# A change to a kernel

A Trainium2 kernel in raw Bass. Each change is traced through the code before it is run; then its result is given, and at the end why.

## The inputs

The reference program's inputs, by name, type and shape:

~~~text
x: float32 [3125, 64]
src: int32 [100000]
dst: int32 [100000]
edge_attr_32: float32 [100000, 32]
L0_gnn_u: float32 [64, 32]
L0_gnn_W1: float32 [160, 32]
L0_gnn_b1: float32 [32]
L0_gnn_W2: float32 [32, 32]
L0_gnn_b2: float32 [32]
L0_gnn_W3: float32 [32, 32]
L0_gnn_b3: float32 [32]
L0_gnn_W4: float32 [160, 32]
L0_gnn_b4: float32 [32]
L0_gnn_W5: float32 [32, 32]
L0_gnn_b5: float32 [32]
L0_gnn_W6: float32 [32, 64]
L0_gnn_b6: float32 [64]
L1_gnn_Wq0: float32 [64, 64]
L1_gnn_bq0: float32 [64]
L1_gnn_Wk0: float32 [64, 64]
L1_gnn_bk0: float32 [64]
L1_gnn_Wv0: float32 [64, 64]
L1_gnn_bv0: float32 [64]
L1_gnn_Ws0: float32 [64, 64]
L1_gnn_bs0: float32 [64]
L1_gnn_ln0_g: float32 [64]
L1_gnn_ln0_b: float32 [64]
L1_gnn_Wq: float32 [3, 64, 64]
L1_gnn_bq: float32 [3, 64]
L1_gnn_Wk: float32 [3, 64, 64]
L1_gnn_bk: float32 [3, 64]
L1_gnn_Wv: float32 [3, 64, 64]
L1_gnn_bv: float32 [3, 64]
L1_gnn_Ws: float32 [3, 64, 64]
L1_gnn_bs: float32 [3, 64]
L1_gnn_ln_g: float32 [3, 64]
L1_gnn_ln_b: float32 [3, 64]
L2_gnn_W1: float32 [4, 4]
L2_gnn_W2: float32 [16, 16]
L2_gnn_epsilons: float32 [4]
L2_gnn_mlp1_w: float32 [16, 128]
L2_gnn_mlp1_b: float32 [16]
L2_gnn_mlp2_w: float32 [6, 16]
L2_gnn_mlp2_b: float32 [6]
L3_gnn_attn_w: float32 [128, 1]
L3_gnn_lin_w: float32 [64, 128]
L3_gnn_lin_b: float32 [64]
~~~

## The kernel

This version passes the check below. Parts that the changes do not touch are left out, as marked.

~~~python
from contextlib import ExitStack, contextmanager
import numpy as np
import concourse.bass as bass
from concourse import mybir
from concourse.alu_op_type import AluOpType as ALU
F32 = mybir.dt.float32
I32 = mybir.dt.int32
U32 = mybir.dt.uint32
BF16 = mybir.dt.bfloat16
ACT = mybir.ActivationFunctionType
AX = mybir.AxisListType
ds = bass.ds
P = 128
N = 3125
F = 64
M = 32
NC = -(-N // P)
NP = NC * P
# ... lines 19 to 24 left out
EP = 4 * QE
T = EP // P
QT = T // 4
ST = BLK // P
PAD_NODE = N
ND5 = 5
HI = 25
XW = 126
LOW = 128
# ... lines 34 to 37 left out
PB = 8
# ... lines 39 to 43 left out
LN_EPS = 1e-5
assert ND * DB >= N and EP >= E and ND * DB <= NP
assert HI * LOW == NP and IT >= WIN + T2 - 1 and IT % P == 0 and CB % 2 == 0 and CB <= NB
class Steps:
    def __init__(self, eng, sem, base=0):
        self.eng, self.sem, self.base, self.n = eng, sem, base, 0
    def mark(self, ins):
        ins.then_inc(self.sem, 1)
        self.n += 1
    def do(self, ins):
        self.mark(ins)
        self.eng.wait_ge(self.sem, self.base + self.n)
class Phase:
    def __init__(self, nc, ctx, name):
        self.nc, self.ctx, self.name = nc, ctx, name
        self.sems = []
    def sb(self, name, shape, dt=F32):
        return self.ctx.enter_context(self.nc.sbuf_tensor(f"{self.name}_{name}", shape, dt))
    def ps(self, name, shape, dt=F32):
        return self.ctx.enter_context(self.nc.psum_tensor(f"{self.name}_{name}", shape, dt))
    def sem(self, name):
        self.sems.append(self.nc.alloc_semaphore(f"{self.name}_{name}"))
        return self.sems[-1]
# ... lines 67 to 71 left out
        ph = Phase(nc, ctx, name)
# ... lines 73 to 75 left out
def chunked(dram, lo=0, hi=NP):
# ... lines 77 to 79 left out
def row(vec):
    return vec.rearrange("(o n) -> o n", o=1)
# ... lines 82 to 121 left out
        cleared, loaded, projected = (ph.sem(n) for n in ("cleared", "loaded", "projected"))
        last_in, zeroed, got_rows, idx_ready, copied = (ph.sem(n) for n in ("last_in", "zeroed", "got_rows", "idx_ready", "copied"))
        stored, dv, po, first_ready, spread = (ph.sem(n) for n in ("stored", "dv", "po", "first_ready", "spread"))
# ... lines 125 to 286 left out
            s.do(dve.tensor_scalar(keep["last"][:, :], keep["last"][:, :], -1.0, None, ALU.add))
# ... lines 288 to 290 left out
            s.do(dve.tensor_tensor(bound_tile[:, 0, :], keep["first"][:, :], away[:, :], ALU.subtract))
            s.do(dve.tensor_tensor(bound_tile[:, 0, :], bound_tile[:, 0, :], has[:, :], ALU.mult))
            dve.tensor_tensor(keep["first_idx"][:, :], bound_tile[:, 0, :], away[:, :], ALU.add).then_inc(first_ready, 1)
def message_phase(nc, io, dram, keep):
    with phase(nc, "ms") as ph:
# ... lines 296 to 308 left out
        sums = [ph.sb(f"sums{u}", [ND5 * HI, 4 * PB, LOW]) for u in range(2)]
        fold = ph.sb("fold", [ND5 * HI, HI])
# ... lines 311 to 323 left out
        wz, weights, staged, generated, binned, evicted, folded = (ph.sem(n) for n in (
            "wz", "weights", "staged", "generated", "binned", "evicted", "folded"))
        multiplied, mm1, mm2, mm3, act1, act2, act3 = (ph.sem(n) for n in ("multiplied", "mm1", "mm2", "mm3", "act1", "act2", "act3"))
        scanned, turned, masked, turned_out = (ph.sem(n) for n in ("scanned", "turned", "masked", "turned_out"))
        out_st = [ph.sem(f"out_st{u}") for u in range(2)]
        dv, ds0, rows_turned, spread, added = (ph.sem(n) for n in ("dv", "ds0", "rows_turned", "spread", "added"))
        cont_st = [ph.sem(f"cont_st{u}") for u in range(2)]
        sums_st = [ph.sem(f"sums_st{u}") for u in range(2)]
        rows_in = [ph.sem(f"rows_in{u}") for u in range(2)]
        attr_in = [ph.sem(f"attr_in{u}") for u in range(2)]
        seq_in = [ph.sem(f"seq_in{u}") for u in range(2)]
        got = [[ph.sem(f"got{u}_{i}") for i in range(ST)] for u in range(2)]
# ... lines 336 to 346 left out
        def loop(eng, body):
            with eng.Fori(0, CB // 2) as it:
                body(it, True, False)
            for it in range(CB // 2, NB // 2):
                body(it, False, it == NB // 2 - 1)
        @block.sync
        def _(sp):
            sp.wait_ge(wz, 1)
            k = 0
            for q in range(4):
                lo = M * q
# ... lines 358 to 377 left out
            with sp.Fori(0, CB // 2):
                for u in range(2):
# ... lines 380 to 384 left out
                    n_out, first = sp.snap(banks), sp.snap(step)
# ... lines 386 to 402 left out
        def _(pool):
            turn = pool.alloc_register("block_turn")
# ... lines 405 to 407 left out
            def body(it):
                for u in range(2):
                    pool.reg_add(turn, turn, 1)
                    now = pool.snap(turn)
                    pool.wait_ge(wz, 1)
                    pool.wait_ge(staged, now)
                    pool.wait_ge(mm1, now)
                    for i in range(ST):
                        for q in range(4):
                            if q == 3 and type(it) is int and (it * 2 + u) * ST + i >= REAL:
                                continue
                            pool.indirect_dma_start(
                                got_s[u][:, i, q, :], None, dram["table_src"],
                                bass.IndirectOffsetOnAxis(st_src[u][:, i, q:q + 1].bitcast(U32), 0)).then_inc(got[u][i], 16)
# ... lines 422 to 426 left out
        def _(dve):
# ... lines 428 to 441 left out
            def stage(b, u):
                dve.tensor_copy(st_src[u][:, :, :].rearrange("p i q -> p q i"),
                                keep["src"][:, :].rearrange("p (q t) -> p q t", q=4)[:, :, ds(b * ST, ST)]).then_inc(staged, 1)
# ... lines 445 to 487 left out
            def body(it, counting, last):
# ... lines 489 to 511 left out
            s.do(dve.tensor_reduce(fold[:, :], keep["ident"][0:ND5 * HI, 0:ND5 * HI].rearrange("p (d h) -> p h d", h=HI), AX.X, ALU.add))
# ... lines 513 to 515 left out
        def _(pe):
# ... lines 517 to 524 left out
            def counts(b, k):
# ... lines 526 to 537 left out
            def body(it, counting, last):
# ... lines 539 to 573 left out
        def _(act):
# ... lines 575 to 578 left out
            def body(it):
# ... lines 580 to 607 left out
def norm_scratch(ph, mid=None, square=None):
    w = {k: ph.sb(f"ln_{k}", [P, NC]) for k in ("mean", "var", "dev", "rstd")}
    w["mid"] = ph.sb("ln_mid", [P, NC, F]) if mid is None else mid
    w["square"] = ph.sb("ln_square", [P, NC, F]) if square is None else square
    w["has_var"], w["has_dev"] = ph.sem("ln_has_var"), ph.sem("ln_has_dev")
    return w
def norm_vector(dve, s, w, k, x, out):
    s.do(dve.tensor_reduce(w["mean"][:, :], x, AX.X, ALU.add))
    s.do(dve.tensor_scalar(w["mean"][:, :], w["mean"][:, :], 1.0 / F, None, ALU.mult))
    s.do(dve.tensor_tensor(w["mid"][:, :, :], x, spread(w["mean"][:, :]), ALU.subtract))
    s.do(dve.tensor_tensor(w["square"][:, :, :], w["mid"][:, :, :], w["mid"][:, :, :], ALU.mult))
    s.do(dve.tensor_reduce(w["var"][:, :], w["square"][:, :, :], AX.X, ALU.add))
    dve.tensor_scalar(w["var"][:, :], w["var"][:, :], 1.0 / F, LN_EPS, ALU.mult, ALU.add).then_inc(w["has_var"], 1)
    dve.wait_ge(w["has_dev"], k)
    s.do(dve.reciprocal(w["rstd"][:, :], w["dev"][:, :]))
    s.mark(dve.tensor_tensor(out, w["mid"][:, :, :], spread(w["rstd"][:, :]), ALU.mult))
def norm_scalar(act, w, k):
    act.wait_ge(w["has_var"], k)
    act.activation(w["dev"][:, :], w["var"][:, :], ACT.Sqrt).then_inc(w["has_dev"], 1)
def node_phase(nc, io, dram, keep):
    with phase(nc, "nd") as ph:
# ... lines 629 to 635 left out
        catT = ph.sb("catT", [P, NP])
        w4, w4u = ph.sb("w4", [P, M]), ph.sb("w4u", [M, M])
        w5, w6 = ph.sb("w5", [M, M]), ph.sb("w6", [M + 1, F])
        u0, b4, b5 = ph.sb("u0", [M, 1]), ph.sb("b4", [M, 1]), ph.sb("b5", [M, 1])
        b4u = ph.sb("b4u", [M, 1])
        a4, a5 = ph.sb("a4", [M, NP]), ph.sb("a5", [M + 1, NP])
        res = ph.sb("res", [P, NC, F])
# ... lines 643 to 650 stand in the diff
        def _(sp):
            for q, e in enumerate(ends):
                sp.dma_start(edge_rows[:, q, :], dram["runs"][e:e + 1, :].to_broadcast([P, 2 * M])).then_inc(rows_in, 16)
# ... lines 654 to 656 left out
            sp.dma_start(w5[:, :], io["L0_gnn_W5"]).then_inc(loaded, 16)
            sp.dma_start(w6[0:M, :], io["L0_gnn_W6"]).then_inc(loaded, 16)
            sp.dma_start(w6[M:M + 1, :], row(io["L0_gnn_b6"])).then_inc(loaded, 16)
# ... lines 660 to 665 stand in the diff
                pool.indirect_dma_start(runs[:, c, :], None, dram["runs"],
                                        bass.IndirectOffsetOnAxis(keep["last_idx"][:, c:c + 1].bitcast(U32), 0)).then_inc(got, 16)
        @block.vector
        def _(dve):
            s = Steps(dve, dv)
            s.mark(dve.memset(a5[M:M + 1, :], 1.0))
            for q, e in enumerate(ends):
                s.do(dve.tensor_scalar(across[:, q, :], keep["first"][:, :], float(e), None, ALU.is_le))
                s.do(dve.scalar_tensor_tensor(across[:, q, :], keep["last"][:, :], float(e), across[:, q, :],
# ... lines 675 to 680 left out
            dve.wait_ge(rows_in, 48)
            dve.wait_ge(got, 16 * NC)
# ... lines 683 to 690 left out
            dve.tensor_tensor(cat[:, :, F + M:P], runs[:, :, M:2 * M], spread(has[:, :], M), ALU.mult).then_inc(joined, 1)
# ... lines 692 to 701 left out
        def _(pe):
# ... lines 703 to 708 left out
            def product(weight, of, rows_, m):
# ... lines 710 to 712 left out
                ins.then_inc(mm, 1)
            pe.wait_ge(copied, 2)
            product(w4[:, :], catT, P, M)
            pe.wait_ge(acted, 1)
            product(w5[:, :], a4, M, M)
            pe.wait_ge(acted, 2)
            for c in range(NC):
                ins = pe.matmul(pt[:, F * c:F * c + F], a5[:, P * c:P * c + P], w6[:, :], start=True, stop=True)
            ins.then_inc(mm, 1)
        @block.scalar
        def _(act):
            act.wait_ge(copied, 2)
            act.wait_ge(mm, 2)
            act.activation(a4[:, :], pt[0:M, 0:NP], ACT.Relu, bias=b4u[:, 0:1]).then_inc(acted, 1)
            act.wait_ge(dv, 1)
            act.wait_ge(mm, 3)
            act.activation(a5[0:M, :], pt[0:M, 0:NP], ACT.Relu, bias=b5[:, 0:1]).then_inc(acted, 1)
            norm_scalar(act, w, 1)
SW = 512
NG = -(-NC // 4)
BLOCKS = [(SW * b, min(SW, N - SW * b)) for b in range(-(-N // SW))]
PAIRS = [(2 * SW * b, min(2 * SW, N - 2 * SW * b)) for b in range(-(-N // (2 * SW)))]
NS = len(PAIRS)
GROUPS = [[(k, min(P, N - P * k)) for k in range(4 * g, min(4 * g + 4, NC))] for g in range(NG)]
HALVES = [(0, 3 * SW), (3 * SW, N)]
# ... lines 738 to 744 stand in the diff
        assert unroll % ring == 0 and unroll % buffers == 0 and unroll <= 4
        self.logs_d = dram["logs"].rearrange("(c p) s -> c p s", p=P)
        self.logs = [ph.sb(f"logs{k}", [P, NP]) for k in range(buffers)]
# ... lines 748 to 756 stand in the diff
        self.flat = self.pa[:, :, :].rearrange("p b n -> p (b n)")
        self.logs_in = [ph.sem(f"logs_in{k}") for k in range(buffers)]
        if counts:
            self.tiny = ph.sb("tiny", [P, 1])
            self.before = [ph.sb(f"before{u}", [P, NP]) for u in range(2)]
            self.prefix_d = dram["prefix"]
            self.counted, self.logged, self.evened = (ph.sem(n) for n in ("counted", "logged", "evened"))
            self.upto_in = [ph.sem(f"upto_in{k}") for k in range(buffers)]
            self.before_in = [ph.sem(f"before_in{u}") for u in range(2)]
            self.stored = [ph.sem(f"stored{k}") for k in range(buffers)]
        self.ready, self.peaked, self.negated, self.exped, self.turned_es, self.even, self.odd, self.weighed, self.summed = (
            ph.sem(n) for n in ("ready", "peaked", "negated", "exped", "turned_es", "even", "odd", "weighed", "summed"))
        self.folded = ph.sem("folded")
    def loop(self, eng, body):
        if self.counts:
            for c in range(NC):
                body(c, c)
            return
        turns = (NC - self.ahead) // self.unroll
        with eng.Fori(0, turns) as it:
            for i in range(self.unroll):
                body(it * self.unroll + i, i)
        for c in range(turns * self.unroll, NC):
            body(c, c)
    def has(self, c):
        return type(c) is not int or c < NC
    def load(self, sp):
# ... lines 784 to 796 left out
        def again(k):
            sp.reg_add(used, used, NS)
            sp.reg_add(done, done, 1)
            n_used, n_done = sp.snap(used), sp.snap(done)
            sp.wait_ge(self.ready, 1)
            sp.wait_ge(self.peaked, n_used)
            sp.dma_start(self.logs[k][:, 0:N], self.logs_d[n_done + (n - 1)]).then_inc(self.logs_in[k], 16)
        with sp.Fori(0, (NC - n) // n):
            for k in range(n):
                again(k)
# ... lines 807 to 813 stand in the diff
                pool.wait_ge(self.peaked, (c - self.buffers + 1) * NS)
                pool.wait_ge(self.stored[k], 16 * (c // self.buffers))
            pool.indirect_dma_start(self.logs[k][:, :], None, self.prefix_d,
                                    bass.IndirectOffsetOnAxis(upto[:, c:c + 1].bitcast(U32), 0)).then_inc(self.upto_in[k], 16)
            if c >= 2:
                pool.wait_ge(self.counted, c - 1)
            pool.indirect_dma_start(self.before[c % 2][:, :], None, self.prefix_d,
# ... lines 821 to 826 stand in the diff
        logs = self.logs[c % self.buffers]
        dve.tensor_tensor(logs[:, 0:N], logs[:, 0:N], self.before[c % 2][:, 0:N], ALU.subtract).then_inc(self.counted, 1)
    def scalar_logs(self, act, c):
        act.wait_ge(self.counted, c + 1)
        for lo, hi in HALVES:
            part = self.logs[c % self.buffers][:, lo:hi]
            act.activation(part, part, ACT.Ln, bias=self.tiny[:, 0:1], scale=float(np.e)).then_inc(self.logged, 1)
    def vector_logs(self, dve, c, h):
        dve.wait_ge(self.logged, c * 2 + h + 1)
        part = self.logs[c % self.buffers][:, HALVES[h][0]:HALVES[h][1]]
        dve.scalar_tensor_tensor(part, part, OFF, part, ALU.mult, ALU.min).then_inc(self.evened, 1)
    def turn(self, pe, ident, c, i, g):
        if g in (0, 3):
            pe.wait_ge(self.exped, c * 2 + (2 if g else 1))
# ... lines 841 to 843 left out
    def apply(self, pe, c, i, w):
        if w == 0:
            pe.wait_ge(self.summed, c + 1)
        if w == NG - 1:
            pe.reg_add(self.evens, self.evens, len(self.by_scalar))
            n = pe.snap(self.evens)
            pe.wait_ge(self.ready, 1)
            pe.wait_ge(self.even, n)
        elif w in self.by_vector:
# ... lines 853 to 855 left out
        for k, m in GROUPS[w]:
            lo = F * (k % 2)
# ... lines 858 to 861 left out
    def fold_sums(self, pe):
        pe.wait_ge(self.summed, NC + 1)
        for c in range(NC):
            ins = pe.matmul(self.flat[:, F * c:F * c + F], self.sums[:, P * c:P * c + P], self.fold[:, :], start=True, stop=True)
        ins.then_inc(self.folded, 1)
# ... lines 867 to 870 left out
    def scalar_even(self, act, c, g):
        act.wait_ge(self.turned_es, c * NG + g + 1)
        to, of = self.group(g)
# ... lines 874 to 887 left out
    def vector_peak(self, dve, c, i, b, scores, scored):
        xs, logs = self.xs[i % self.ring], self.logs[i % self.buffers]
        lo, m = PAIRS[b]
        if b == 0:
# ... lines 892 to 894 left out
            else:
# ... lines 896 to 898 left out
                dve.wait_ge(self.ready, 1)
                dve.wait_ge(self.logs_in[i % self.buffers], n_in)
        dve.reg_add(self.blocks, self.blocks, 1)
        n = dve.snap(self.blocks)
        dve.wait_ge(self.ready, 1)
        dve.wait_ge(scored, n)
        dve.tensor_tensor_reduce(xs[:, lo:lo + m], scores(b, lo, m), logs[:, lo:lo + m],
                                 1.0, -3e38, ALU.add, ALU.max, self.peaks[:, b:b + 1]).then_inc(self.peaked, 1)
    def vector_neg(self, dve, c, i):
        neg = self.neg[i % self.unroll]
        dve.wait_ge(self.peaked, (c + 1) * NS)
        dve.tensor_reduce(neg[:, :], self.peaks[:, :], AX.X, ALU.max).then_inc(self.dv, 1)
        dve.wait_ge(self.dv, c + 1)
        dve.tensor_scalar(neg[:, :], neg[:, :], -1e29, -1.0, ALU.max, ALU.mult).then_inc(self.negated, 1)
    def vector_odd(self, dve, c, g):
        dve.wait_ge(self.turned_es, c * NG + g + 1)
        to, of = self.group(g)
        dve.tensor_copy(to, of).then_inc(self.odd, 1)
    def vector_out(self, dve, c, i):
        dve.wait_ge(self.weighed, c + 1)
        dve.tensor_copy(self.sums[:, ds(c * P, P)], self.pa[:, 7, 0:P]).then_inc(self.summed, 1)
# ... lines 920 to 925 stand in the diff
        dve.wait_ge(self.exped, 2 * NC)
        s.do(dve.tensor_reduce(self.den[:, :], self.parts[:, :].rearrange("p (c h) -> p c h", h=2), AX.X, ALU.add))
        s.do(dve.tensor_scalar(self.den[:, :], self.den[:, :], 1e-30, None, ALU.max))
# ... lines 929 to 992 stand in the diff
                if b == 0:
                    pe.wait_ge(staged, c + 1)
                if not fresh:
                    pe.wait_ge(sm.peaked, c * NS + b - 1)
                lo, m = PAIRS[b]
                q = q_st[i % 3]
                ins = pe.matmul(pa[:, 2 * (b % 2), 0:min(m, SW)], q[0:F, :], kT[0:F, lo:lo + min(m, SW)],
                                start=True, stop=True, tile_position=(0, 0))
                if m > SW:
# ... lines 1002 to 1011 stand in the diff
                def turn(g):
                    sm.turn(pe, keep["ident"][:, :], c, i, g)
                def apply(g):
                    sm.apply(pe, c, i, g)
                turn(0)
                turn(1)
# ... lines 1018 to 1022 stand in the diff
                turn(3)
                turn(4)
                apply(2)
                turn(5)
                apply(3)
                turn(6)
                look(2)
                look(3)
# ... lines 1031 to 1053 stand in the diff
                    sm.vector_counts(dve, c)
                for c in range(2):
                    for hf in range(2):
# ... lines 1057 to 1071 stand in the diff
                def logs(hf):
                    if l == 0 and sm.has(c + 3):
                        sm.vector_logs(dve, c + 3, hf)
                sm.vector_odd(dve, c, 1)
# ... lines 1076 to 1078 left out
                logs(0)
                sm.vector_odd(dve, c, 5)
                peak(2)
                peak(3)
# ... lines 1083 to 1126 stand in the diff
                sm.scalar_even(act, c, 2)
                if sm.has(c + 3):
                    act.wait_ge(scored, (c + 1) * NS)
                    stage(c + 3, i + 3)
                if sm.has(c + 1):
                    sm.scalar_exp(act, c + 1, i + 1, 0)
                sm.scalar_even(act, c, 4)
# ... lines 1134 to 1143 stand in the diff
SB = 8
TB = 4 * SB
HB = QT // SB
SBLK = SB * P
RING = 3
TURN = 2 * RING
assert HB % TURN == 1 and HB > TURN
assert NC <= TB and HB % 2 == 1 and HB * SB == QT and 2 * H16 == M
def sheaf_tables_phase(nc, io, dram, keep):
    with phase(nc, "st") as ph:
# ... lines 1154 to 1158 left out
        root = ph.sb("root", [P, NC])
        heads = ph.sb("heads", [P, M])
        pt = ph.ps("pt", [P, 7 * 512])
        zero, loaded, turned, copied, mm, rooted, dv, stored, spread = (ph.sem(n) for n in (
# ... lines 1163 to 1166 left out
        def _(sp):
# ... lines 1168 to 1172 left out
            for d in range(D4):
                lo = H16 * d
# ... lines 1175 to 1207 left out
            dve.tensor_copy(mix[:, 2 * H16:2 * H16 + F], keep["ident"][0:F, 0:F])
            s.do(dve.tensor_reduce(same[:, :], keep["ident"][0:F, 0:F].rearrange("p (d f) -> p f d", d=D4), AX.X, ALU.add))
# ... lines 1210 to 1225 left out
def sheaf_phase(nc, io, dram, keep):
    with phase(nc, "sh") as ph:
# ... lines 1228 to 1261 left out
        got = [ph.sem(f"got{r}") for r in range(RING)]
        seq_in = [ph.sem(f"seq_in{u}") for u in range(2)]
        rows_in = [ph.sem(f"rows_in{u}") for u in range(2)]
# ... lines 1265 to 1270 left out
        def loop(eng, body):
            body(1, 0)
            with eng.Fori(0, HB // TURN - 1) as it:
                for c in range(2, TURN + 2):
                    body(c, it)
            for c in range(2, TURN + 2):
                body(c, HB // TURN - 1)
# ... lines 1278 to 1281 left out
        def ring(c, it):
# ... lines 1283 to 1291 left out
        def _(sp):
# ... lines 1293 to 1298 left out
            def load(b, at, c):
                u, r = c % 2, c % RING
                for k in range(4):
                    of = dram["cont"][k:k + 1, ds(at, SBLK)]
# ... lines 1303 to 1330 left out
        def _(pool):
            turn = pool.alloc_register("sheaf_turn")
            pool.reg_mov(turn, 0)
            def body(c, it):
# ... lines 1335 to 1337 left out
                now = pool.snap(turn)
# ... lines 1339 to 1350 left out
        def _(dve):
            dve.memset(w2[:, :], 0.0).then_inc(zero, 1)
            def stage(b, u):
                dve.tensor_copy(st_src[u][:, :, :].rearrange("p i k -> p k i"),
                                keep["src"][:, :].rearrange("p (k t) -> p k t", k=4)[:, :, ds(b * SB, SB)]).then_inc(staged, 1)
# ... lines 1356 to 1382 left out
            def messages(n, r, s, middle=lambda: None, between=lambda: None):
                dve.wait_ge(filled, n * 5 + 5)
                columns = basis[:, :, :, :, :].rearrange("p m k u r -> p (m k) u r")
# ... lines 1386 to 1539 left out
        def _(act):
# ... lines 1541 to 1544 left out
            def sources(c, it):
                r, turns = ring(c, it)
                act.wait_ge(got[r], gathered(number(c, it)) or turns * 512 + 512)
                act.activation(zin[:, :, :], got_s[r][:, :, 0:M], ACT.Copy).then_inc(zined, 1)
            def roots(n):
# ... lines 1550 to 1579 left out
            def body(c, it):
                n, last = number(c, it), number(c - 1, it)
                roots(n)
                if not is_block(n, HB):
                    sources(c + 1, it)
                if not is_block(n, 1):
                    sums_out(last, (0, 1))
                if not is_block(n, HB):
                    hide(number(c + 1, it))
                    entries_out(number(c + 1, it))
                if not is_block(n, 1):
                    sums_out(last, (2, 3))
                    store(last)
# ... lines 1593 to 1596 left out
def sheaf_node_phase(nc, io, dram, keep):
    with phase(nc, "sn") as ph:
        agg = ph.sb("agg", [P, NC, F])
# ... lines 1600 to 1604 left out
        loaded, got, dv, lowered, grew, tanhed = (ph.sem(n) for n in ("loaded", "got", "dv", "lowered", "grew", "tanhed"))
# ... lines 1606 to 1621 left out
                s.do(dve.tensor_scalar(across[:, q, :], keep["first"][:, :], float(e), None, ALU.is_le))
                s.do(dve.scalar_tensor_tensor(across[:, q, :], keep["last"][:, :], float(e), across[:, q, :], ALU.is_gt, ALU.mult))
# ... lines 1624 to 1652 left out
def attention_phase(nc, io, dram, keep, out):
    with phase(nc, "at") as ph:
# ... lines 1655 to 1661 left out
        res = ph.sb("res", [P, NC, F])
        w = norm_scratch(ph)
        sm = Softmax(nc, ph, dram, "a", ring=4, buffers=2, unroll=4, ahead=3, by_scalar=tuple(range(NG)), by_vector=())
        fT = sm.esT[0:F, :, :].rearrange("p k n -> p (k n)")
        sm.dv = ph.sem("peak_steps")
        v, pa, flat = sm.v, sm.pa, sm.flat
        (loaded, turned, copied, mm, low_made, scored, dv, joined, back, normed, done) = (ph.sem(n) for n in (
            "loaded", "turned", "copied", "mm", "low_made", "scored", "dv", "joined", "back", "normed", "done"))
# ... lines 1670 to 1682 left out
        def _(pe):
# ... lines 1684 to 1698 left out
            def body(c, i):
                for g in (0, 1, 2):
                    sm.turn(pe, keep["ident"][:, :], c, i, g)
                for g in (3, 4, 5, 6):
                    sm.apply(pe, c, i, g - 3)
                    sm.turn(pe, keep["ident"][:, :], c, i, g)
                for g in (4, 5, 6):
                    sm.apply(pe, c, i, g)
# ... lines 1707 to 1717 left out
        def _(dve):
# ... lines 1719 to 1728 left out
            def prepare(c, i, b):
                xs = sm.xs[i % 4]
                lo, m = PAIRS[b]
# ... lines 1732 to 1742 left out
            def body(c, i):
                if not sm.has(c + 2):
                    return
                dve.wait_ge(sm.turned_es, c * NG + 1)
                for b in range(NS):
                    prepare(c + 2, i + 2, b)
                    if b:
                        peak(c + 2, i + 2, b - 1)
                peak(c + 2, i + 2, NS - 1)
                sm.vector_neg(dve, c + 2, i + 2)
# ... lines 1753 to 1767 left out
        def _(act):
# ... lines 1769 to 1773 left out
            def body(c, i):
                for g in (0, 1, 2):
                    sm.scalar_even(act, c, g)
                if sm.has(c + 1):
                    sm.scalar_exp(act, c + 1, i + 1, 0)
                for g in (3, 4, 5, 6):
                    sm.scalar_even(act, c, g)
                if sm.has(c + 1):
                    sm.scalar_exp(act, c + 1, i + 1, 1)
                sm.scalar_out(act, c)
            sm.loop(act, body)
            norm_scalar(act, w, 1)
def program(nc, io, out):
    def scratch(name, shape, dt=F32):
        return nc.dram_tensor(name, shape, dt, kind="Internal").ap()
    dram = {
        "table_src": scratch("table_src", (NP, M)), "table_dst": scratch("table_dst", (NP, M)),
        "prefix": scratch("prefix", ((IT + 1) * ND5, NP)), "runs": scratch("runs", (EP, 2 * M)),
        "src_tiles": scratch("src_tiles", (T, P), I32),
        "logs": scratch("logs", (NP, N)),
        "sheaf_src": scratch("sheaf_src", (NP, WS)),
# ... lines 1795 to 1797 left out
    with ExitStack() as ctx:
        def sb(name, shape, dt=F32):
            return ctx.enter_context(nc.sbuf_tensor(name, shape, dt))
        keep = {n: sb(n, [P, NC]) for n in ("nid", "first", "last", "degree", "out_deg")}
# ... lines 1802 to 1804 left out
        keep["ident"] = sb("ident", [P, P])
        keep["x"] = sb("x", [P, NC, F])
        keep["upto"], keep["upto_before"] = sb("upto", [P, NC], I32), sb("upto_before", [P, NC], I32)
        with ExitStack() as ctx:
# ... lines 1809 to 1816 stand in the diff
        with ExitStack() as ctx:
            keep["src_tab"], keep["dst_tab"] = sb("src_tab", [P, NC, WS]), sb("dst_tab", [P, NC, M])
            keep["dis"] = sb("dis", [P, NC])
# ... lines 1820 to 1825 left out
def kernel(**inputs):
# ... lines 1827 to 1833 left out
    of = np.full(EP, PAD_NODE, src.dtype)
# ... lines 1835 to 1855 left out
    io = {k: nc.dram_tensor(f"in_{k}", v.shape, mybir.dt.from_np(v.dtype), kind="ExternalInput").ap()
          for k, v in arrays.items()}
# ... lines 1858 to 1861 left out
~~~

## The check

Each version is built for the chip and then run in the instruction-level simulator with its race detector on. The run must end, and the outputs must be finite and agree with the reference within bounds. A version can fail by a data race, a semaphore race, a deadlock, NaN or inf, wrong values, a read of memory that it has not written, or a refusal by the build. The simulator fills memory that was never written with NaN and refuses most reads of bytes that still belong to an earlier tile.

## Change 1, to the kernel above

~~~diff
--- before.py
+++ after.py
@@ -643,8 +643,8 @@
         w = norm_scratch(ph)
         pt = ph.ps("pt", [P, 7 * 512])
         pu = ph.ps("pu", [P, 512])
-        loaded, got, joined, turned, copied, mm, acted, dv, rows_in = (ph.sem(n) for n in (
-            "loaded", "got", "joined", "turned", "copied", "mm", "acted", "dv", "rows_in"))
+        loaded, got, joined, turned, copied, mm, acted, dv, rows_in, weighted = (ph.sem(n) for n in (
+            "loaded", "got", "joined", "turned", "copied", "mm", "acted", "dv", "rows_in", "weighted"))
         block = ph.block()
         ends = [QE * (q + 1) - 1 for q in range(3)]
         @block.sync
@@ -660,6 +660,8 @@
             sp.dma_start(u0[:, :], column(io["L0_gnn_u"][0, :])).then_inc(loaded, 16)
             sp.dma_start(b4[:, :], column(io["L0_gnn_b4"])).then_inc(loaded, 16)
             sp.dma_start(b5[:, :], column(io["L0_gnn_b5"])).then_inc(loaded, 16)
+            load_conv_weights(sp, io, keep["conv"][0], 0, weighted)
+            sp.wait_ge(weighted, 16 * CONV_LOADS)
         @block.gpsimd
         def _(pool):
             for c in range(NC):
@@ -738,7 +740,7 @@
 AUG = F + 1
 assert NG == 7 and NS == 4
 class Softmax:
-    def __init__(self, nc, ph, dram, l, ring, buffers, unroll, ahead, counts=False, by_scalar=(0, 2, 4, 6), by_vector=(1, 3, 5)):
+    def __init__(self, nc, ph, dram, l, ring, buffers, unroll, ahead, counts=False, by_scalar=(0, 2, 4, 6), by_vector=(1, 3, 5), whole=True):
         self.l, self.ring, self.buffers, self.unroll, self.ahead, self.counts = l, ring, buffers, unroll, ahead, counts
         self.by_scalar, self.by_vector = by_scalar, by_vector
         assert sorted(by_scalar + by_vector) == list(range(NG)) and by_scalar[-1] == NG - 1
@@ -748,9 +750,11 @@
         self.xs = [ph.sb(f"xs{u}", [P, N]) for u in range(ring)]
         self.esT = ph.sb("esT", [P, NC, P])
         self.v = ph.sb("v", [P, NC, F])
-        self.sums = ph.sb("sums", [P, NP])
+        self.sums = ph.sb("sums", [P, NP if whole else ring * P])
         self.fold = ph.sb("fold", [P, F])
-        self.parts, self.den = ph.sb("parts", [P, 2 * NC]), ph.sb("den", [P, NC])
+        self.parts = ph.sb("parts", [P, 2 * NC])
+        if whole:
+            self.den = ph.sb("den_all", [P, NC])
         self.peaks = ph.sb("peaks", [P, NS])
         self.neg = [ph.sb(f"neg{u}", [P, 1]) for u in range(unroll)]
         self.pa = ph.ps("pa", [P, 8, SW])
@@ -807,7 +811,7 @@
         for c in range((NC - n) // n * n, NC):
             if c + n < NC:
                 again(c % n)
-    def pool_counts(self, pool, upto, before):
+    def pool_counts(self, pool, upto, before, after):
         def gather(c):
             k = c % self.buffers
             if c >= self.buffers:
@@ -821,6 +825,7 @@
                                     bass.IndirectOffsetOnAxis(before[:, c:c + 1].bitcast(U32), 0)).then_inc(self.before_in[c % 2], 16)
         for c in range(NC):
             gather(c)
+            after(c)
     def vector_counts(self, dve, c):
         dve.wait_ge(self.upto_in[c % self.buffers], 16 * (c // self.buffers + 1))
         dve.wait_ge(self.before_in[c % 2], 16 * (c // 2 + 1))
@@ -920,6 +925,10 @@
     def scalar_out(self, act, c):
         act.wait_ge(self.weighed, c + 1)
         act.activation(self.sums[:, ds(c * P, P)], self.pa[:, 7, 0:P], ACT.Copy).then_inc(self.summed, 1)
+    def vector_sums(self, dve, c, i):
+        lo = P * (i % self.ring)
+        dve.wait_ge(self.weighed, c + 1)
+        dve.tensor_copy(self.sums[:, lo:lo + P], self.pa[:, 7, 0:P]).then_inc(self.summed, 1)
     def vector_fold(self, dve, ident):
         dve.tensor_tensor(self.fold[:, :], ident[:, 0:F], ident[:, F:P], ALU.add)
     def vector_mean(self, dve, s, out):
@@ -929,64 +938,129 @@
         s.do(dve.reciprocal(self.den[:, :], self.den[:, :]))
         dve.wait_ge(self.folded, 1)
         s.mark(dve.tensor_tensor(out, self.flat[:, 0:NC * F].rearrange("p (c f) -> p c f", f=F), spread(self.den[:, :]), ALU.mult))
+def conv_weights(ctx, nc, k):
+    def sb(name, shape):
+        return ctx.enter_context(nc.sbuf_tensor(f"conv{k}_{name}", shape, F32))
+    return {"q": sb("wq", [AUG, 2 * F]), "k": sb("wk", [AUG, F]), "vs": sb("wvs", [AUG, 2 * F]),
+            "gain": sb("gain", [P, F]), "offset": sb("offset", [P, F])}
+CONV_LOADS = 12
+def load_conv_weights(sp, io, w, l, weighted):
+    if l == 0:
+        W = {k: io[f"L1_gnn_W{k}0"] for k in "qkvs"}
+        B = {k: io[f"L1_gnn_b{k}0"] for k in "qkvs"}
+        g_d, b_d = io["L1_gnn_ln0_g"], io["L1_gnn_ln0_b"]
+    else:
+        W = {k: io[f"L1_gnn_W{k}"][l - 1] for k in "qkvs"}
+        B = {k: io[f"L1_gnn_b{k}"][l - 1, :] for k in "qkvs"}
+        g_d, b_d = io["L1_gnn_ln_g"][l - 1, :], io["L1_gnn_ln_b"][l - 1, :]
+    for to, columns in ((w["k"], "k"), (w["q"], "qq"), (w["vs"], "vs")):
+        for n, of in enumerate(columns):
+            sp.dma_start(to[0:F, F * n:F * n + F], W[of]).then_inc(weighted, 16)
+            sp.dma_start(to[F:AUG, F * n:F * n + F], row(B[of])).then_inc(weighted, 16)
+    sp.dma_start(w["gain"][:, :], row(g_d).to_broadcast([P, F])).then_inc(weighted, 16)
+    sp.dma_start(w["offset"][:, :], row(b_d).to_broadcast([P, F])).then_inc(weighted, 16)
 def conv_phase(nc, io, dram, keep, l):
     with phase(nc, f"c{l}") as ph:
+        weights = keep["conv"][l % 2]
         kT, qT = ph.sb("kT", [P, NP]), ph.sb("qT", [P, NP])
-        wq, wk, wvs = ph.sb("wq", [P, 2 * F]), ph.sb("wk", [P, 2 * F]), ph.sb("wvs", [P, 2 * F])
         q_st = [ph.sb(f"q_st{u}", [P, P]) for u in range(3)]
         res = ph.sb("res", [P, NC, F])
-        gain, offset = ph.sb("gain", [P, F]), ph.sb("offset", [P, F])
-        sm = Softmax(nc, ph, dram, l, ring=3, buffers=3, unroll=3, ahead=2, counts=(l == 0))
-        mid, square, agg = (t[:, 0:NC * F].rearrange("p (c f) -> p c f", f=F) for t in sm.xs)
-        w = norm_scratch(ph, mid, square)
+        sm = Softmax(nc, ph, dram, l, ring=3, buffers=3, unroll=3, ahead=2, counts=(l == 0), whole=False)
+        joined = [ph.sb(f"joined{u}", [P, F]) for u in range(2)]
+        den, stats, moments = ph.sb("den", [P, 1]), ph.sb("stats", [P, 6]), ph.sb("moments", [P, 2])
+        rstd, variance, power = (ph.sb(n, [P, 1]) for n in ("rstd", "variance", "power"))
         sm.dv = ph.sem("peak_steps")
         v, pa, flat = sm.v, sm.pa, sm.flat
         hT = sm.esT[:, :, :].rearrange("p k n -> p (k n)")
-        (blank, loaded, turned, copied, mm, acted, staged, scored, dv) = (ph.sem(n) for n in (
-            "blank", "loaded", "turned", "copied", "mm", "acted", "staged", "scored", "dv"))
+        (blank, weighted, turned, flipped_even, flipped_odd, q_made, k_made, vs_made, q_out, k_even, k_odd, vs_out, staged, scored,
+         dv, spread_known, guarded, rooted, halved) = (ph.sem(n) for n in (
+             "blank", "weighted", "turned", "flipped_even", "flipped_odd", "q_made", "k_made", "vs_made", "q_out", "k_even", "k_odd",
+             "vs_out", "staged", "scored", "dv", "spread_known", "guarded", "rooted", "halved"))
         block = ph.block()
-        if l == 0:
-            W = {k: io[f"L1_gnn_W{k}0"] for k in "qkvs"}
-            B = {k: io[f"L1_gnn_b{k}0"] for k in "qkvs"}
-            g_d, b_d = io["L1_gnn_ln0_g"], io["L1_gnn_ln0_b"]
-        else:
-            W = {k: io[f"L1_gnn_W{k}"][l - 1] for k in "qkvs"}
-            B = {k: io[f"L1_gnn_b{k}"][l - 1, :] for k in "qkvs"}
-            g_d, b_d = io["L1_gnn_ln_g"][l - 1, :], io["L1_gnn_ln_b"][l - 1, :]
         h = keep["x"] if l == 0 else keep["h"]
+        NORMS = 2 if l == 3 else 1
+        BANKS = [(SW * b, min(SW, NP - SW * b)) for b in range(NG)]
+        Q_BANK = {0: 7, 1: 4, 2: 5, 3: 6, 4: 7, 5: 4, 6: 5}
+        VS_BANK = (6, 7, 4, 5, 6, 7, 4)
+        def loop(eng, body):
+            if l == 0:
+                for c in range(NC):
+                    body(c, c, c - 1)
+                return
+            body(0, 0, -1)
+            turns = (NC - 3) // 3
+            with eng.Fori(0, turns) as it:
+                for i in range(1, 4):
+                    body(it * 3 + i, i, it * 3 + (i - 1))
+            for c in range(3 * turns + 1, NC):
+                body(c, c, c - 1)
         @block.sync
         def _(sp):
-            sp.wait_ge(blank, 1)
-            for to, pair in ((wq, "qq"), (wk, "kk"), (wvs, "vs")):
-                for lo, of in zip((0, F), pair):
-                    sp.dma_start(to[0:F, lo:lo + F], W[of]).then_inc(loaded, 16)
-                    sp.dma_start(to[F:AUG, lo:lo + F], row(B[of])).then_inc(loaded, 16)
-            sp.dma_start(gain[:, :], row(g_d).to_broadcast([P, F])).then_inc(loaded, 16)
-            sp.dma_start(offset[:, :], row(b_d).to_broadcast([P, F])).then_inc(loaded, 16)
+            if l < 3:
+                load_conv_weights(sp, io, keep["conv"][(l + 1) % 2], l + 1, weighted)
             sm.load(sp)
+            if l < 3:
+                sp.wait_ge(weighted, 16 * CONV_LOADS)
         @block.gpsimd
         def _(pool):
+            pool.memset(hT[F:AUG, :], 1.0).then_inc(blank, 1)
+            pool.wait_ge(blank, 1)
+            pool.memset(power[:, :], -0.5).then_inc(blank, 1)
+            pool.wait_ge(blank, 2)
+            def root(n):
+                pool.wait_ge(spread_known, n)
+                pool.tensor_scalar(variance[:, :], moments[:, 1:2], LN_EPS, None, ALU.add).then_inc(guarded, 1)
+                pool.wait_ge(guarded, n)
+                pool.tensor_tensor(rstd[:, :], variance[:, :], power[:, :], ALU.pow).then_inc(rooted, 1)
             if l == 0:
-                sm.pool_counts(pool, keep["upto"], keep["upto_before"])
+                sm.pool_counts(pool, keep["upto"], keep["upto_before"], lambda c: root(c - 5) if c > 5 else None)
+                for n in range(NC - 5, NC + 1):
+                    root(n)
+            else:
+                turn = pool.alloc_register(f"roots{l}")
+                pool.reg_mov(turn, 0)
+                with pool.Fori(0, NC * NORMS):
+                    pool.reg_add(turn, turn, 1)
+                    now = pool.snap(turn)
+                    pool.wait_ge(blank, 1)
+                    root(now)
         @block.tensor
         def _(pe):
-            for c in range(NC):
-                ins = pe.transpose(flat[0:F, P * c:P * c + P], h[:, c, :], keep["ident"][:, :])
-            ins.then_inc(turned, 1)
-            pe.wait_ge(loaded, 16 * 14)
-            pe.wait_ge(copied, 1)
-            for n, weight in enumerate((wq, wk)):
-                if n:
-                    pe.wait_ge(acted, n)
-                for k in range(0, NP, SW):
-                    m = min(SW, NP - k)
-                    ins = pe.matmul(flat[:, k:k + m], weight[:, :], hT[:, k:k + m], start=True, stop=True)
-                ins.then_inc(mm, 1)
-            pe.wait_ge(acted, 2)
-            for c in range(NC):
-                ins = pe.matmul(flat[:, P * c:P * c + P], hT[:, P * c:P * c + P], wvs[:, :], start=True, stop=True)
-            ins.then_inc(mm, 1)
-            pe.wait_ge(copied, 2)
+            for g in range(NG):
+                for k, m in GROUPS[g]:
+                    ins = pe.transpose(flat[0:F, P * k:P * k + P], h[:, k, :], keep["ident"][:, :])
+                ins.then_inc(turned, 1)
+            def flipped(g):
+                pe.wait_ge(flipped_odd if g % 2 else flipped_even, g // 2 + 1)
+            def q_product(g):
+                lo, m = BANKS[g]
+                pe.matmul(pa[:, Q_BANK[g], 0:m], weights["q"][:, :], hT[0:AUG, lo:lo + m], start=True, stop=True).then_inc(q_made, 1)
+            def more_q(g):
+                if g in (1, 3):
+                    pe.wait_ge(k_even, 3 if g == 1 else 4)
+                elif g == 2:
+                    pe.wait_ge(k_odd, 3)
+                else:
+                    pe.wait_ge(q_out, {4: 1, 5: 2, 6: 3}[g])
+                q_product(g)
+            def vs_product(g):
+                if g < 4:
+                    pe.wait_ge(q_out, g + 4)
+                else:
+                    pe.wait_ge(vs_out, g - 3)
+                for j, (k, m) in enumerate(GROUPS[g]):
+                    ins = pe.matmul(pa[:, VS_BANK[g], P * j:P * j + P], hT[0:AUG, P * k:P * k + P], weights["vs"][:, :],
+                                    start=True, stop=True)
+                ins.then_inc(vs_made, 1)
+            pe.wait_ge(blank, 2)
+            flipped(0)
+            q_product(0)
+            for g in range(NG):
+                lo, m = BANKS[g]
+                half = F * (g % 2)
+                flipped(g)
+                pe.matmul(pa[half:half + F, g, 0:m], weights["k"][:, :], hT[0:AUG, lo:lo + m], start=True, stop=True,
+                          tile_position=(0, half)).then_inc(k_made, 1)
             pe.sem_inc(sm.summed, 1)
             sm.tensor_counter(pe)
             def scores(c, i, b, fresh=False):
@@ -1002,10 +1076,36 @@
                     ins = pe.matmul(pa[:, 2 * (b % 2) + 1, 0:m - SW], q[F:P, :], kT[F:P, lo + SW:lo + m],
                                     start=True, stop=True, tile_position=(F, 0))
                 ins.then_inc(scored, 1)
-            for c in range(2):
-                for b in range(NS):
-                    scores(c, c, b, fresh=(c == 0 and b < 2))
-            def body(c, i):
+            def first(b):
+                pe.wait_ge(k_even, b + 1)
+                pe.wait_ge(k_odd, min(b + 1, 3))
+                scores(0, 0, b, fresh=(b < 2))
+            first(0)
+            pe.wait_ge(k_even, 2)
+            first(1)
+            more_q(1)
+            more_q(2)
+            first(2)
+            more_q(3)
+            first(3)
+            more_q(4)
+            scores(1, 1, 0)
+            more_q(5)
+            more_q(6)
+            scores(1, 1, 1)
+            vs_product(0)
+            vs_product(1)
+            scores(1, 1, 2)
+            vs_product(2)
+            vs_product(3)
+            scores(1, 1, 3)
+            for g in (4, 5, 6):
+                vs_product(g)
+            pe.wait_ge(vs_out, NG)
+            def fold(c, i):
+                lo = P + F * (i % 3)
+                pe.matmul(pa[:, 7, lo:lo + F], sm.sums[:, P * (i % 3):P * (i % 3) + P], sm.fold[:, :], start=True, stop=True).then_inc(sm.folded, 1)
+            def body(c, i, last):
                 def look(b):
                     if sm.has(c + 2):
                         scores(c + 2, i + 2, b)
@@ -1018,6 +1118,9 @@
                 turn(2)
                 look(0)
                 look(1)
+                if i:
+                    pe.wait_ge(sm.summed, c + 1)
+                    fold(last, i - 1)
                 apply(0)
                 apply(1)
                 turn(3)
@@ -1031,23 +1134,23 @@
                 apply(4)
                 apply(5)
                 apply(6)
-            sm.loop(pe, body)
-            sm.fold_sums(pe)
+            loop(pe, body)
+            pe.wait_ge(sm.summed, NC + 1)
+            fold(NC - 1, NC - 1)
         @block.vector
         def _(dve):
-            for t in (wq, wk, wvs):
-                ins = dve.memset(t[F:P, :], 0.0)
-            ins.then_inc(blank, 1)
-            dve.memset(hT[F:P, :], 1.0)
             if l == 0:
                 dve.memset(sm.tiny[:, :], 1e-18)
             sm.vector_fold(dve, keep["ident"])
-            dve.wait_ge(turned, 1)
-            dve.tensor_copy(hT[0:F, :], flat[0:F, 0:NP]).then_inc(copied, 1)
-            dve.wait_ge(mm, 3)
-            vs = flat[:, 0:NC * P].rearrange("p (c f) -> p c f", f=P)
-            dve.tensor_copy(v[:, :, :], vs[:, :, 0:F]).then_inc(sm.ready, 1)
-            dve.tensor_copy(res[:, :, :], vs[:, :, F:P]).then_inc(copied, 1)
+            dve.sem_inc(sm.ready, 1)
+            for g in (1, 3, 5):
+                lo, m = BANKS[g]
+                dve.wait_ge(turned, g + 1)
+                dve.tensor_copy(hT[0:F, lo:lo + m], pa[0:F, g, 0:m]).then_inc(flipped_odd, 1)
+            for g in (1, 3, 5):
+                lo, m = BANKS[g]
+                dve.wait_ge(k_made, g + 1)
+                dve.tensor_copy(kT[F:P, lo:lo + m], pa[F:P, g, 0:m]).then_inc(k_odd, 1)
             sm.vector_counters(dve)
             if l == 0:
                 for c in range(3):
@@ -1057,15 +1160,64 @@
                         sm.vector_logs(dve, c, hf)
             def of_pair(b, lo, m):
                 return flat[:, 2 * SW * (b % 2):2 * SW * (b % 2) + m]
-            for c in range(2):
-                for b in range(NS):
-                    sm.vector_peak(dve, c, c, b, of_pair, scored)
-                sm.vector_neg(dve, c, c)
+            def values(g):
+                k, n = GROUPS[g][0][0], len(GROUPS[g])
+                vs = pa[:, VS_BANK[g], 0:P * n].rearrange("p (c f) -> p c f", f=P)
+                dve.wait_ge(vs_made, g + 1)
+                dve.tensor_copy(v[:, k:k + n, :], vs[:, :, 0:F])
+                if l:
+                    dve.tensor_tensor(res[:, k:k + n, :], vs[:, :, F:P], h[:, k:k + n, :], ALU.add).then_inc(vs_out, 1)
+                else:
+                    dve.tensor_copy(res[:, k:k + n, :], vs[:, :, F:P]).then_inc(vs_out, 1)
+            for b in range(NS):
+                sm.vector_peak(dve, 0, 0, b, of_pair, scored)
+            sm.vector_neg(dve, 0, 0)
+            sm.vector_peak(dve, 1, 1, 0, of_pair, scored)
+            sm.vector_peak(dve, 1, 1, 1, of_pair, scored)
+            values(0)
+            values(1)
+            sm.vector_peak(dve, 1, 1, 2, of_pair, scored)
+            values(2)
+            values(3)
+            sm.vector_peak(dve, 1, 1, 3, of_pair, scored)
+            sm.vector_neg(dve, 1, 1)
+            for g in (4, 5, 6):
+                values(g)
             if l == 0:
                 sm.vector_counts(dve, 3)
                 for hf in range(2):
                     sm.vector_logs(dve, 2, hf)
-            def body(c, i):
+            def moments_of(s, x, n):
+                s.do(dve.bn_stats(stats[:, :], x))
+                dve.sem_inc(halved, 1)
+                dve.bn_aggr(moments[:, :], stats[:, :]).then_inc(spread_known, 1)
+                dve.wait_ge(spread_known, n)
+            PER = 9 if l == 3 else 7
+            def finish(c, i):
+                s = Steps(dve, dv, c * PER)
+                a, b = (t[:, :] for t in joined)
+                lo = P + F * (i % 3)
+                def chunk(t):
+                    return t[:, ds(c, 1), :].rearrange("p o f -> p (o f)")
+                dve.wait_ge(sm.ready, 1)
+                dve.wait_ge(sm.exped, c * 2 + 2)
+                s.do(dve.tensor_scalar(den[:, :], sm.parts[:, ds(c * 2, 1)], sm.parts[:, ds(c * 2 + 1, 1)], 1e-30, ALU.add, ALU.max))
+                s.do(dve.reciprocal(den[:, :], den[:, :]))
+                dve.wait_ge(sm.folded, c + 1)
+                s.do(dve.scalar_tensor_tensor(a, pa[:, 7, lo:lo + F], den[:, 0:1], chunk(res), ALU.mult, ALU.add))
+                moments_of(s, a, c * NORMS + 1)
+                s.do(dve.scalar_tensor_tensor(b, a, moments[:, 0:1], weights["gain"][:, :], ALU.subtract, ALU.mult))
+                dve.wait_ge(rooted, c * NORMS + 1)
+                s.do(dve.scalar_tensor_tensor(a, b, rstd[:, 0:1], weights["offset"][:, :], ALU.mult, ALU.add))
+                if l < 3:
+                    s.do(dve.tensor_scalar(chunk(keep["h"]), a, 0.0, None, ALU.max))
+                else:
+                    s.do(dve.scalar_tensor_tensor(b, a, 0.0, chunk(keep["x"]), ALU.max, ALU.add))
+                    moments_of(s, b, c * NORMS + 2)
+                    dve.wait_ge(rooted, c * NORMS + 2)
+                    s.do(dve.tensor_scalar(chunk(keep["x"]), b, moments[:, 0:1], rstd[:, 0:1], ALU.subtract, ALU.mult))
+                assert s.n == PER
+            def body(c, i, last):
                 def peak(b):
                     if sm.has(c + 2):
                         sm.vector_peak(dve, c + 2, i + 2, b, of_pair, scored)
@@ -1083,44 +1235,43 @@
                 if sm.has(c + 2):
                     sm.vector_neg(dve, c + 2, i + 2)
                 logs(1)
-                sm.vector_out(dve, c, i)
+                if i:
+                    finish(last, i - 1)
+                sm.vector_sums(dve, c, i)
                 if l == 0 and sm.has(c + 4):
                     sm.vector_counts(dve, c + 4)
-            sm.loop(dve, body)
-            s = Steps(dve, dv)
-            sm.vector_mean(dve, s, agg)
-            dve.wait_ge(dv, s.n)
-            s.do(dve.tensor_tensor(res[:, :, :], res[:, :, :], agg, ALU.add))
-            if l:
-                s.do(dve.tensor_tensor(res[:, :, :], res[:, :, :], h[:, :, :], ALU.add))
-            norm_vector(dve, s, w, 1, res[:, :, :], agg)
-            dve.wait_ge(dv, s.n)
-            def per_feature(vec):
-                return vec[:, :].rearrange("p (o f) -> p o f", o=1).to_broadcast([P, NC, F])
-            dve.wait_ge(loaded, 16 * 14)
-            s.do(dve.tensor_tensor(agg, agg, per_feature(gain), ALU.mult))
-            s.do(dve.tensor_tensor(agg, agg, per_feature(offset), ALU.add))
-            s.do(dve.tensor_scalar(keep["h"][:, :, :], agg, 0.0, None, ALU.max))
-            if l == 3:
-                s.do(dve.tensor_tensor(res[:, :, :], keep["x"][:, :, :], keep["h"][:, :, :], ALU.add))
-                norm_vector(dve, s, w, 2, res[:, :, :], keep["x"][:, :, :])
+            loop(dve, body)
+            finish(NC - 1, NC - 1)
         @block.scalar
         def _(act):
-            act.wait_ge(mm, 1)
-            act.activation(qT[:, :], flat[:, 0:NP], ACT.Copy, scale=float(F) ** -0.5).then_inc(acted, 1)
-            act.wait_ge(mm, 2)
-            act.activation(kT[:, :], flat[:, 0:NP], ACT.Copy).then_inc(acted, 1)
-            act.wait_ge(acted, 1)
+            for g in (0, 2, 4, 6):
+                lo, m = BANKS[g]
+                act.wait_ge(turned, g + 1)
+                act.activation(hT[0:F, lo:lo + m], pa[0:F, g, 0:m], ACT.Copy).then_inc(flipped_even, 1)
+            def q_rows(g):
+                lo, m = BANKS[g]
+                act.wait_ge(q_made, g + 1)
+                act.activation(qT[:, lo:lo + m], pa[:, Q_BANK[g], 0:m], ACT.Copy, scale=float(F) ** -0.5).then_inc(q_out, 1)
             def stage(c, i):
                 act.activation(q_st[i % 3][:, :], qT[:, ds(c * P, P)], ACT.Copy).then_inc(staged, 1)
-            for c in range(3):
-                stage(c, c)
+            q_rows(0)
+            act.wait_ge(q_out, 1)
+            stage(0, 0)
+            for g in (0, 2, 4, 6):
+                lo, m = BANKS[g]
+                act.wait_ge(k_made, g + 1)
+                act.activation(kT[0:F, lo:lo + m], pa[0:F, g, 0:m], ACT.Copy).then_inc(k_even, 1)
+            stage(1, 1)
+            stage(2, 2)
             if l == 0:
                 for c in range(3):
                     sm.scalar_logs(act, c)
+            for g in range(1, NG):
+                q_rows(g)
+            act.wait_ge(q_out, NG)
             for hf in range(2):
                 sm.scalar_exp(act, 0, 0, hf)
-            def body(c, i):
+            def body(c, i, last):
                 sm.scalar_even(act, c, 0)
                 if l == 0 and sm.has(c + 3):
                     sm.scalar_logs(act, c + 3)
@@ -1134,10 +1285,7 @@
                 sm.scalar_even(act, c, 6)
                 if sm.has(c + 1):
                     sm.scalar_exp(act, c + 1, i + 1, 1)
-            sm.loop(act, body)
-            norm_scalar(act, w, 1)
-            if l == 3:
-                norm_scalar(act, w, 2)
+            loop(act, body)
 D4 = 4
 H16 = F // D4
 WS = 2 * H16 + F
@@ -1809,8 +1957,9 @@
             keep["cell"], keep["low"] = sb("cell", [P, IT, 2], BF16), sb("low", [P, IT, 2], BF16)
             setup_phase(nc, io, dram, keep)
             message_phase(nc, io, dram, keep)
-        node_phase(nc, io, dram, keep)
         with ExitStack() as ctx:
+            keep["conv"] = [conv_weights(ctx, nc, k) for k in range(2)]
+            node_phase(nc, io, dram, keep)
             keep["h"] = sb("h", [P, NC, F])
             for l in range(4):
                 conv_phase(nc, io, dram, keep, l)
~~~

### Trace

1. Hunks in order.
- Node phase: semaphore `weighted`, 12 weight DMAs into `keep["conv"][0]`, and a wait.
- `Softmax`: flag `whole`; `sums` shrinks to `ring * P`; `den` becomes `den_all` or is absent.
- `pool_counts`: an `after` callback. New `vector_sums`.
- New `conv_weights` and `load_conv_weights`.
- Conv phase setup: rotating weights, `joined`, `den`, `stats`, `moments`, `rstd`, `variance`, `power`, 19 semaphores, a new loop split.
- Pool: memsets and `root`.
- PE: per-bank transposes and q, k, vs products, plus `fold` into bank 7.
- DVE: per-bank copies, `values`, and `finish` per chunk.
- ACT: per-bank copies; the norm calls go.
- Program: conv weights allocated before `node_phase`.

2. Weights. "k" gives 2 DMAs, "qq" 4, "vs" 4, gain and offset 2: 12 = `CONV_LOADS`. `sp.wait_ge(weighted, 16 * CONV_LOADS)` waits for the full 192. Phase l reads set l%2 and fills set (l+1)%2. Growth is 2 × (512+256+512+256+256) = 3584 bytes per partition in the node phase, while the conv phase loses `sums`, `den`, norm scratch and old weights. Only rows 0..64 exist in q, k and vs, and the products use `hT[0:AUG]`, so the removed zero fill is not needed.

3. Prologue banks. Transposes of group g write bank g; the flips wait for `turned` g+1. The k product into bank g follows `flipped(g)`: evens write partitions 0..63, odds 64..127 with tile position (0, 64). The first scores pair writes banks 0 and 1 after `k_even` 1 and `k_odd` 1. Pair 1 needs g2 and g3: `k_even` 2, `k_odd` 2. Pair 2 needs g4 and g5: 3 and 3. Pair 3 needs g6: `k_even` 4. All match.

4. Do the q and vs products reuse a bank too soon? q1 in bank 4 waits `k_even` 3 (g4 read). q2 in 5 waits `k_odd` 3. q3 in 6 waits `k_even` 4. q4 in 7 waits `q_out` 1. q5 in 4 waits 2, and q6 in 5 waits 3. vs0 in bank 6 waits `q_out` 4, vs1 in 7 waits 5, vs2 in 4 waits 6, vs3 in 5 waits 7. vs4, vs5 and vs6 wait `vs_out` 1, 2, 3. Every previous reader is named. `pe.wait_ge(vs_out, NG)` also covers `v`, and precedes the first turn, so `esT` is not overwritten while `hT` is live.

5. Can the prologue lock? ACT makes q row 0, stages, copies k, then for l=0 waits `counted` 3. DVE gives that before its first peak. q rows 1..6 then answer `more_q`. DVE's order peak(1,1), values 0 and 1, peak(1,2), values 2 and 3, peak(1,3) is PE's order. No cycle.

6. Does `root` lock the pool for l=0? `finish(0)` in body 1 waits `rooted` 1, made after gather(6). gather(6) needs `peaked` 16, chunks 0..3; chunk 3's peaks stand in body 1 before `finish`. It needs `counted` 5, index 4, counted at the end of body 0. The logs of chunk 3 are evened in body 0, so their store can run. In the middle, finish(c-1) needs gather(c+5), with `peaked` for chunk c+2 and `counted` index c+3, both earlier on DVE. Callbacks give roots 1..19 and the tail `range(20, 26)` gives 20..25. It closes.

7. Loop split. `turns` = 22//3 = 7, so the loop covers c = 1..21, then 22, 23, 24. At c=21, c+3 = 24 exists. c and i agree mod 3, so `sums`, `xs`, `neg` and `q_st` slots agree. `PER`: 7 steps for l<3; for l=3, six plus three is 9. The `n_in` counter lines are left out.

8. `rstd`, `variance`, `moments`: DVE writes `moments` for n+1 only after waiting `rooted` n, which follows `guarded` n. `rstd` is last read in an `s.do` before `spread_known` n+1. Bytes are ordered. `stats` is waited by `s.do` before `bn_aggr`. The Trainium skill does not say whether GpSimd takes `ALU.pow`; that stays a risk, not a finding.

9. `finish` operands: one PSUM tensor, `res` in SBUF, and `den` as a [P,1] scalar. Legal for VectorE, with one PSUM tensor input. `parts` for chunk c is waited by `exped` c*2+2. Input `h` was last read by transposes and `values`, all before the first `finish`, so writing `keep["h"]` is ordered.

10. Bank 7 in the steady loop. PE in body c: `pe.wait_ge(sm.summed, c + 1)`, `fold(last, i - 1)` into `pa[:, 7, lo:lo + F]` with lo = 128, 192 or 256, then apply(0)..apply(6). The weighted sum is read at `self.pa[:, 7, 0:P]`, so the applies write bank 7 columns 0..127. Is the fold's start flag harmful? It clears written bits of bank 7 before apply(0) opens its group, and `summed` c+1 says the old sum was copied out. No loss of values; the later clear by apply leaves the fold's data.

11. Who reads bank 7 meanwhile? DVE in body c: `finish(last, i - 1)` executes `scalar_tensor_tensor(a, pa[:, 7, lo:lo + F], ...)` before `vector_sums`, which alone waits `weighed` c+1. The read waits `folded` c, met before apply(0) is issued. Does something hold the applies back until that read? `apply` waits `summed` c+1, given by the previous `vector_sums`, and the even/odd counts, which come from `scalar_even` and `vector_odd` ahead of `finish`. Does something hold the read until the applies end? Its waits are `ready`, `exped` 2c, `folded` and its own `dv` steps, and later `spread_known` and `rooted`. None follows apply(6).

12. With c=1: PE folds chunk 0 to columns 128..191, then applies chunk 1 to columns 0..127. DVE passes `folded` 1, and its last tie to PE is peak(3), satisfied by look(3), which stands before apply(4), (5), (6). So the read of bank 7 and those writes have no edge in either direction. Columns differ, but the Trainium skill on PSUM says a TensorE write and a VectorE access in one bank and quadrant collide even at disjoint columns, and asks for semaphores by bank and quadrant. The read spans all partitions, so a shared quadrant is certain. The final `finish(NC - 1, NC - 1)` is safe, since no apply follows.

13. Remaining: attention keeps `whole=True`, so `den` and full `sums` exist there. `halved` is never waited. `dve.sem_inc(sm.ready, 1)` no longer stands for `v`, but step 4's `vs_out` wait does.

14. Ranking: the only missing edge is bank 7 in every body from c=1, of every conv layer, and it is absent on any schedule. It is byte-disjoint, so a detector keyed to bytes alone would let it through, with numbers intact. The second risk is `ALU.pow` on GpSimd. Prologue, pool order and counts all close. The forecast is a race report for the PSUM bank, with a pass as the main alternative.

Verdict before the run: it fails with a data race (chance of passing: 46 in 100).

### Result

The version failed with a data race.

~~~text
PsumBankConflict: PSUM bank conflict (core 0): DVE READ(c0_pa) and the earlier PE WRITE(c0_pa) both use PSUM bank 7, partitions 0-31, and nothing orders them: the earlier instruction is PE instruction #2669 and engine DVE is only synchronized with PE instructions through #2662.
Prior Instruction I-3533 :  PE Matmult out=[dt.float32@c0_pa_set+3584:[[4096, 64], [1, 128]]] in=[dt.float32@c0_esT_set+2816:[[3200, 128], [1, 128]], dt.float32@c0_v_set+1408:[[1600, 128], [1, 64]]] start_tensor_calc=False stop_tensor_calc=False tile_size=(128, 64) tile_position=(0, 0) 
Current Instruction I-5529 : DVE TensorScalarPtr wait:S[c0_folded]>=1 out=[dt.float32@c0_joined0_set:[[64, 128], [1, 64]]] in=[dt.float32@c0_pa_set+3712:[[4096, 128], [1, 64]], dt.float32@c0_den_set:[[1, 128], [1, 1]], dt.float32@c0_res_set:[[1600, 128], [1, 64]]] op0=AluOpType.mult reverse0=False op1=AluOpType.add reverse1=False apply_transpose=False is_tensor_scalar_addr=False is_scalar_tensor_tensor=True is_tensor_tensor_scan=False negate_second_output=False  update:S[c0_dv]++1
~~~

## Trying a fix

Step 12 found this: PE #2669 writes `pa` bank 7, the `DVE` read waits only for `c0_folded`, and `DVE` knows PE through #2662. The read needs `weighed` c+1 first; the following `vector_sums` then orders it before the next `fold`.

~~~diff
--- before.py
+++ after.py
@@ -1237,4 +1237,5 @@
                 logs(1)
                 if i:
+                    dve.wait_ge(sm.weighed, c + 1)
                     finish(last, i - 1)
                 sm.vector_sums(dve, c, i)
~~~

The read now follows apply(6) of its body, and `s.do` finishes it before `vector_sums` raises `summed`, which holds the next bank 7 write. No cycle appears: the applies need only earlier `DVE` work, and `vector_sums` already waited for the same count. The last `finish` needs no such wait. A clear of written bits leaves the folded data. What remains is a fault hidden behind the first, such as `ALU.pow` or the Pool order. Chance of passing: 77 in 100.

The patched version passed the check.

The pass confirms the ordering from `apply(6)` through the read to the next `fold`, and that folded data survives the applies' start flags; the patched version was not run on a chip. The lines of `apply` that raise `weighed` and set its start flags are left out of the listing, so both are taken from how they are used and from the pass. The patch cures the fault. It also holds the two `den` steps of `finish` behind the applies; a wait just before the read would do.

## Why change 1 failed

The deciding rule, in the message and the PSUM page, is bank × quadrant, not bytes. The page reports `PSUM_COLLISION` and mostly wrong reads even at disjoint columns, so a chip is exposed (not run).

Before the change, `fold_sums` ran after the loop, behind `summed` at `NC + 1`, and `vector_mean` read its result after `folded`; its results lay in columns 0 to 1599 of `flat`, banks 0 to 3, and no matmul of that phase was left to run beside the read.

The trace in hindsight. The forecast was right. Steps 10 to 12 decided it: fold before the applies, the DVE read with no tie to the last of them, and the shared bank and quadrant.

Step 11 is false in "met before apply(0) is issued": the fold is only issued first, and `folded` rises when it completes. The missing edge does not depend on it. In the bodies of the last two chunks, which step 12 does not trace, `peak(3)` does nothing and the last tie is earlier still, so the fault is the same.

Step 2 says too much: the conv phase keeps a `sums` of `ring * P` columns and a `den` of one column, and layer 3 fills no weight set. The outcome does not rest on it.

Step 14's doubt about a detector keyed to bytes is settled: this one goes by bank. The `ALU.pow` doubt of step 8 is settled for the check, since the patched version keeps it; on a chip it is not run.

To carry over. When a result is placed in spare columns of a PSUM bank that matmuls still write, check that every VectorE or ScalarE access to it is ordered with every matmul into that bank and quadrant, those issued after the producer included.
